# A change to a kernel

A Trainium2 kernel in raw Bass. Each change is traced through the code before it is run; then its result is given, and at the end why.

## The inputs

From the reference program:

~~~python
kernel_name = 'mk_early_fusion_d2_tok_img256_r4_1a2104'
~~~

The reference program's inputs, by name, type and shape:

~~~text
x: float32 [128, 1, 224, 224]
txt: float32 [128, 32, 64]
L0_tok_W: float32 [7, 64]
L0_tok_b: float32 [64]
L0_attn_ln_w: float32 [64]
L0_attn_ln_b: float32 [64]
L0_attn_Wu: float32 [64, 128]
L0_attn_bu: float32 [128]
L0_attn_Wv: float32 [64, 128]
L0_attn_bv: float32 [128]
L0_attn_Wbase: float32 [64, 128]
L0_attn_bbase: float32 [128]
L0_attn_q_w: float32 [1, 128]
L0_attn_q_b: float32 [1, 128]
L0_attn_k_w: float32 [1, 128]
L0_attn_k_b: float32 [1, 128]
L0_attn_w_rel: float32 [2047]
L0_attn_Wo: float32 [128, 64]
L0_attn_bo: float32 [64]
L0_ffn_hl_w: float32 [4, 16, 64]
L0_ffn_hl_b: float32 [4, 16]
L0_ffn_wq: float32 [4, 4, 16, 16]
L0_ffn_wk: float32 [4, 16, 16]
L0_ffn_wv: float32 [4, 16, 16]
L0_ffn_gate_w: float32 [4, 4, 64]
L0_ffn_gate_b: float32 [4, 4]
L0_ffn_ln_g: float32 [16]
L0_ffn_ln_b: float32 [16]
L0_ffn_fc1_w: float32 [16, 16]
L0_ffn_fc1_b: float32 [16]
L0_ffn_fc2_w: float32 [16, 16]
L0_ffn_fc2_b: float32 [16]
L0_ffn_fnorm_g: float32 [16]
L0_ffn_fnorm_b: float32 [16]
L0_ffn_fgate_w: float32 [4, 64]
L1_attn_Wk: float32 [64, 64]
L1_attn_Wv: float32 [64, 64]
L1_attn_Wr: float32 [64, 64]
L1_attn_Wo: float32 [64, 64]
L1_attn_Wk_ffn: float32 [64, 256]
L1_attn_Wv_ffn: float32 [256, 64]
L1_attn_Wr_ffn: float32 [64, 64]
L1_attn_g1: float32 [64]
L1_attn_b1: float32 [64]
L1_attn_g2: float32 [64]
L1_attn_b2: float32 [64]
L1_attn_spatial_decay: float32 [64]
L1_attn_spatial_first: float32 [64]
L1_ffn_Wr: float32 [64, 64]
L1_ffn_br: float32 [64]
L1_ffn_W1: float32 [64, 64, 128]
L1_ffn_b1: float32 [64, 128]
L1_ffn_W2: float32 [64, 128, 64]
L1_ffn_b2: float32 [64, 64]
~~~

## The kernel

This version passes the check below. Parts that the changes do not touch are left out, as marked.

~~~python
from contextlib import ExitStack
import numpy as np
import concourse.bass as bass
from concourse import mybir
F32 = mybir.dt.float32
BF16 = mybir.dt.bfloat16
U32 = mybir.dt.uint32
ALU = mybir.AluOpType
ACT = mybir.ActivationFunctionType
AX_X = mybir.AxisListType.X
ds = bass.ds
B, IMG, TXT, D = 128, 224, 32, 64
GRID = 8
NTOK = GRID * GRID + TXT
# ... lines 15 to 20 left out
NH, NE, DH = 4, 4, 16
NM = NH * NE
# ... lines 23 to 32 left out
def wait(eng, sem, value):
    if isinstance(value, int) and value <= 0:
        return
    eng.wait_ge(sem, value)
# ... lines 37 to 52 left out
class Link:
    def __init__(self, eng, sem, g, per, at=0):
        self.eng, self.sem, self.base, self.per, self.n = eng, sem, g * per + at, per - at, 0
    def __call__(self, ins):
        self.n += 1
        assert self.n <= self.per
        ins.then_inc(self.sem, 1)
        self.eng.wait_ge(self.sem, self.base + self.n)
def build(nc, t_in, out):
    ctx = ExitStack()
    with ctx:
        def sb(name, shape, dt=F32):
            return ctx.enter_context(nc.sbuf_tensor(name, shape, dt))
        def sem(name):
# ... lines 67 to 78 left out
        PS = ctx.enter_context(nc.psum_tensor("PS", [P, 8, 512], F32))
# ... lines 80 to 93 left out
        lo_, hi_ = slice(0, 64), slice(64, 128)
        every = slice(None)
# ... lines 96 to 139 left out
        f_wq = sb("f_wq", [P, 2, NE, P])
        f_wk = sb("f_wk", [P, 2, P])
        f_wv = sb("f_wv", [P, 2, D])
        f_gw = sb("f_gw", [P, 2, NH * NE])
# ... lines 144 to 147 left out
        for k in range(2):
            late_loads.append((f_hl[64 * k:64 * k + 64, k, :], t_in["t_hl_w"]))
            late_loads.append((f_fg[64 * k:64 * k + 64, k, :], t_in["t_fgate_w"]))
            for n in range(NH):
                rows = slice(64 * k + DH * n, 64 * k + DH * n + DH)
# ... lines 153 to 158 left out
        for n in range(NH):
            late_loads.append((f_gw[64 * (n % 2):64 * (n % 2) + 64, n // 2, NE * n:NE * n + NE],
# ... lines 161 to 168 left out
        f_gb = weight("f_gb", [1, G, NH * NE],
# ... lines 170 to 190 left out
        cmask = tabs("cmask", [NTOK, NE, NTOK // 2]).bitcast(BF16)
# ... lines 192 to 223 left out
        qF = tb("qF", [P, 2, NE, G * NTOK])
# ... lines 225 to 229 left out
        Pe = tx("Pe", [NTOK, 2, 2, NE * NTOK])
        negmax = tx("negmax", [NTOK, 2, 2, NE])
        PT = tx("PT", [NTOK, 2, NH, NE * NTOK])
        OTf = tx("OTf", [P, 2, NE * NTOK])
# ... lines 234 to 295 left out
        xb = te("xb", [P, 4, EB, D])
        wx = te("wx", [P, 4, EB, NHX + D])
        xT = te("xT", [D + 1, 2, EB * SLOT])
        hT = te("hT", [P, 2, EB * SLOT])
        yb = te("yb", [P, 2, EB, D])
        Y2g = te("Y2g", [NTOK, B * D])
        zt = sb("zt", [P, 1024])
        wpack = t_in["t_experts"]
        XD = nc.dram_tensor("routed_rows", (NBLK * SLOT, D), F32, kind="Internal").ap()
        YD = nc.dram_tensor("expert_rows", (NBLK * SLOT, D), F32, kind="Internal").ap()
        weights_in = sem("weights_in")
        late_in, zeros_set = sem("late_in"), sem("zeros_set")
        txt_in = sem("txt_in")
        img_in = [sem("img_in0"), sem("img_in1")]
        const_set, mask_set = sem("const_set"), sem("mask_set")
        rows_done, rows_kept = sem("rows_done"), sem("rows_kept")
        cols_done, cols_kept = sem("cols_done"), sem("cols_kept")
        wrep_done, gsel_done = sem("wrep_done"), sem("gsel_done")
        tok_done, tok_kept = sem("tok_done"), sem("tok_kept")
        tokT_done, tokT_kept = sem("tokT_done"), sem("tokT_kept")
        hank_done, rope_chain, rope_set = sem("hank_done"), sem("rope_chain"), sem("rope_set")
        ln_chain = sem("ln_chain")
        ln_var, ln_rstd, ln_xn = sem("ln_var"), sem("ln_rstd"), sem("ln_xn")
        ln_xT, ln_xF = sem("ln_xT"), sem("ln_xF")
        a_proj, a_silu = sem("a_proj"), sem("a_silu")
# ... lines 321 to 328 stand in the diff
        out_sem = sem("out_sem")
        (d_xr, d_lg, d_lgS, d_m8, d_i8, d_top, d_chain, d_diff, d_exp, d_oh, d_cnt, d_nblk, d_base, d_off, d_rank, d_rankS, d_slots, d_cmp, d_blkp, d_blk, zeros_out, scat, e_ones, e_xT, e_xTs, e_up, e_h, e_down, e_y, e_go, d_go, d_sum, d_comb) = map(sem, (
            "d_xr d_lg d_lgS d_m8 d_i8 d_top d_chain d_diff d_exp d_oh d_cnt d_nblk d_base d_off d_rank d_rankS d_slots d_cmp d_blkp d_blk zeros_out scat e_ones e_xT e_xTs e_up e_h e_down e_y e_go d_go d_sum d_comb").split())
        e_in = [sem(f"e_in{u}") for u in range(4)]
        e_st = [sem(f"e_st{u}") for u in range(2)]
        gath = [sem(f"gath{c}") for c in range(4)]
        block = ctx.enter_context(nc.Block())
        x_img = t_in["x"].rearrange("(g i) o (c p) w -> g p (i o c) w", i=G, c=2)
        def bank(i, parts, cols):
            return PS[0:parts, i, 0:cols]
        def hgroup(g):
            return H[:, ds(g * GC, GC)]
        def ln_sums(eng, g, u, k):
            c = ln_chain
            c0 = k * NG * 5 + g * 5
            v = hgroup(g).rearrange("p (b d) -> p b d", d=D)
            s = stat[0:NTOK, u, 0, 0:G]
            m = stat[0:NTOK, u, 1, 0:G]
            xcg, sqg = xc[0:NTOK, u, :], sq[0:NTOK, u, :]
            eng.tensor_reduce(s, v, AX_X, ALU.add).then_inc(c, 1)
            eng.wait_ge(c, c0 + 1)
            eng.tensor_scalar(m, s, -1.0 / D, None, ALU.mult).then_inc(c, 1)
            eng.wait_ge(c, c0 + 2)
            eng.tensor_tensor(xcg.rearrange("p (b d) -> p b d", d=D), v,
                              m.unsqueeze(2).broadcast_to([NTOK, G, D]), ALU.add).then_inc(c, 1)
# ... lines 354 to 396 left out
        def _(pe):
# ... lines 398 to 464 left out
            def a_scores(g, u):
                pe.wait_ge(a_rope, g + 1)
                wait(pe, a_kern, g)
                for b in range(G):
                    t = slice(b * NTOK, (b + 1) * NTOK)
                    mm = pe.matmul(PS[0:NTOK, K_, t], ka[:, u, t], qa[:, u, t], start=True, stop=True)
                mm.then_inc(a_qk_done, 1)
            def a_attend(g, u):
# ... lines 473 to 475 left out
                for b in range(G):
                    t = slice(b * NTOK, (b + 1) * NTOK)
# ... lines 478 to 504 left out
            def b_transpose(g, u):
                pe.wait_ge(ln_xn, NG + g + 1)
                wait(pe, b_vx, g)
                wait(pe, b_pad, g)
                to_features(xn[0:NTOK, u, :], F_).then_inc(ln_xT, 1)
            def b_heads(g, u):
                pe.wait_ge(ln_xF, NG + g + 1)
                pe.matmul(bank(F_, P, FC), f_hl[:, :, :].rearrange("p k d -> p (k d)"), xF[:, u, :],
                          start=True, stop=True).then_inc(b_sx, 1)
            def b_values(g, u):
                pe.wait_ge(b_sxF, g + 1)
                for q in range(2):
                    pe.matmul(PS[0:NTOK, F_, q * P:(q + 1) * P], sxF[:, u, q * NTOK:(q + 1) * NTOK],
                              f_wv[:, :, :].rearrange("p k d -> p (k d)"), start=True, stop=True)
                to_tokens(sxF[:, u, :], F_, GC).then_inc(b_vs, 1)
            def project(w, u, bk):
                for par in range(2):
                    o = PS[:, bk, 0:G * NTOK].rearrange("p (q r t) -> p q r t", q=2, r=2)[:, :, par, :]
                    mm = pe.matmul(o, w[:, par, :], sxF[:, u, :].rearrange("p (q t) -> p q t", q=2),
                                   start=True, stop=True)
                return mm
            def b_keys(g, u):
                wait(pe, b_gd, g - 2)
                project(f_wk, u, Q_).then_inc(b_k, 1)
            def b_query(e):
                def stage(g, u):
                    pe.wait_ge(b_kk, g + 1)
                    wait(pe, b_qk, g * NE + e)
                    project(f_wq[:, :, e, :], u, Q_).then_inc(b_q, 1)
                return stage
            def tokens(b):
                return slice(b * NTOK, (b + 1) * NTOK)
            def b_scores(b, p):
                def stage(g, u):
                    k = (g * G + b) * 2 + p
# ... lines 540 to 546 stand in the diff
                        for i in range(2):
                            rows = slice(32 * (2 * p + i), 32 * (2 * p + i) + DH)
                            mm = pe.matmul(PS[0:NTOK, i, e * NTOK:(e + 1) * NTOK], qF[rows, u, e, tokens(b)],
                                           kF[rows, u, tokens(b)], start=False, stop=True, skip_group_check=True)
                    mm.then_inc(b_s, 1)
                return stage
            def b_turn(b, p):
                def stage(g, u):
                    k = (g * G + b) * 2 + p
                    for i in range(2):
                        pe.wait_ge(b_exp, 2 * k + i + 1)
                        wait(pe, b_ptk, 2 * k - 1 + i)
                        for e in range(NE):
                            t = slice(e * NTOK, (e + 1) * NTOK)
                            mm = pe.transpose(PS[0:NTOK, T0_ + i, t], Pe[:, p, i, t], ident[0:NTOK, 0:NTOK])
                        mm.then_inc(b_pt, 1)
                return stage
            def b_attend(b):
                def stage(g, u):
                    pe.wait_ge(b_ptk, (g * G + b) * 4 + 4)
                    if b == 0:
                        pe.wait_ge(b_vx, g + 1)
                    wait(pe, b_o, g * G + b)
                    for n in range(NH):
                        mm = pe.matmul(PS[32 * n:32 * n + 32, O_, 0:NE * NTOK], Vx[:, u, b * NH + n, :], PT[:, b % 2, n, :],
                                       start=True, stop=True)
                    mm.then_inc(b_av, 1)
                return stage
            def b_back(b):
                def stage(g, u):
                    pe.wait_ge(b_avk, g * G + b + 1)
                    for e in range(NE):
                        mm = pe.transpose(PS[0:NTOK, O_, e * P:(e + 1) * P], OTf[:, b % 2, e * NTOK:(e + 1) * NTOK],
                                          ident[:, :])
                    mm.then_inc(b_bt, 1)
                return stage
            def b_outT(k):
                def stage(g, u):
                    pe.wait_ge(b_om, g * G + 2 * k + 2)
                    if k == 0:
                        pe.wait_ge(b_qk, (min(g + 3, NG) if isinstance(g, int) else g + 3) * NE)
                    else:
                        pe.wait_ge(b_oF, g * 2 + 1)
                    for c in range(4):
                        mm = pe.transpose(PS[:, Q_, c * NTOK:(c + 1) * NTOK],
                                          OT[:, u, 2 * k + c // 2, (c % 2) * P:(c % 2 + 1) * P], ident[0:NTOK, 0:NTOK])
                    mm.then_inc(b_oT, 1)
                return stage
            def b_gates(g, u):
                pe.wait_ge(b_oF, g * 2 + 2)
# ... lines 597 to 599 left out
                    for h in range(2):
                        mm = pe.matmul(PS[0:NTOK, Q_, b * NM:(b + 1) * NM], OF[:, b * 2 + h, :], f_gw[:, h, :],
                                       start=False, stop=True, skip_group_check=True)
                mm.then_inc(b_gate, 1)
            def b_fx(g, u):
                pe.wait_ge(b_hn, g + 1)
                wait(pe, b_wd, g)
                to_features(hn[:, :], Z_).then_inc(b_fxT, 1)
            def b_fc1s(g, u):
                pe.wait_ge(b_fxF, g + 1)
                pe.matmul(bank(Z_, P, FC), f_fc1[:, 0, :], fxF[:, :], start=True, stop=True).then_inc(b_fc1, 1)
            def b_fc2s(g, u):
                pe.wait_ge(b_h1, g + 1)
                pe.matmul(bank(Z_, P, FC), f_fc2[:, 0, :], h1[:, :], start=True, stop=True).then_inc(b_fc2, 1)
            def b_yTs(g, u):
                pe.wait_ge(b_y, g + 1)
                to_tokens(yF[:, :], Z_).then_inc(b_yT, 1)
            def b_foTs(g, u):
                pe.wait_ge(b_fo, g + 1)
                to_features(fo[:, :], Z_).then_inc(b_foT, 1)
            def b_fgates(g, u):
                pe.wait_ge(b_foF, g + 1)
                for q in range(2):
                    mm = pe.matmul(PS[0:NTOK, Z_, q * 2 * NH:(q + 1) * 2 * NH], foF[:, q * NTOK:(q + 1) * NTOK],
# ... lines 624 to 637 stand in the diff
                pe.wait_ge(ln_xn, 2 * NG + g + 1)
                wait(pe, ln_xF, 2 * NG + g)
                to_features(xn[0:NTOK, u, :], T_).then_inc(ln_xT, 1)
            def flat(w):
                return w[:, :, :].rearrange("p k d -> p (k d)")
            def c_kvr(g, u):
                pe.wait_ge(ln_xF, 2 * NG + g + 1)
                wait(pe, c_kvS, g)
                pe.matmul(PS[:, A_, 0:FC], flat(c_wk), xF[:, u, :], start=True, stop=True)
                pe.matmul(PS[:, A_, FC:2 * FC], flat(c_wv), xF[:, u, :], start=True, stop=True)
                pe.matmul(PS[:, R_, 0:FC], flat(c_wr), xF[:, u, :], start=True, stop=True).then_inc(c_kv, 1)
            def c_out(g, u):
                pe.wait_ge(c_sy, g + 1)
                wait(pe, c_x2, g)
                for q in range(2):
                    mm = pe.matmul(PS[0:NTOK, OO, q * P:(q + 1) * P], sy[:, q * NTOK:(q + 1) * NTOK], flat(c_wo),
                                   start=True, stop=True)
                mm.then_inc(c_wod, 1)
            def c_transpose2(g, u):
                pe.wait_ge(c_xn2, g + 1)
                wait(pe, c_h2F, g)
                to_features(xn2[:, u, :], T2).then_inc(c_xT2, 1)
            def c_mix(g, u):
                pe.wait_ge(c_h2F, g + 1)
# ... lines 662 to 736 left out
        def _(act):
# ... lines 738 to 749 left out
            for j in range(GRID):
                act.wait_ge(tok_done, j + 1)
                o = tokF[:, :].rearrange("p (b i j) -> p b i j", i=GRID, j=GRID)[:, :, :, j]
                act.activation(o, PS[:, 6 + j % 2, :].rearrange("p (b i) -> p b i", i=GRID), ACT.Identity,
                               bias=tokb[:, :]).then_inc(tok_kept, 1)
# ... lines 755 to 758 left out
            def a_features(g, u):
                act.wait_ge(ln_xT, g + 1)
                wait(act, a_proj, (g - 1) * 4)
                act.activation(xF[:, u, :], bank(T_, P, FC), ACT.Identity, bias=a_lnb[:, :],
                               scale=a_lnw[:, :]).then_inc(ln_xF, 1)
            def a_silus(g, u):
                wait(act, a_rope, g - 1)
                wait(act, a_uo, g - 1)
                for k, (bk, dst, bias) in enumerate(((B_, Bs, a_bb), (S_, Bw, a_bs), (U_, U, a_bu))):
                    act.wait_ge(a_proj, g * 4 + k + 1)
                    act.activation(dst[:, u, :], bank(bk, P, G * NTOK), ACT.Silu, bias=bias[:, :]).then_inc(a_silu, 1)
# ... lines 770 to 774 left out
            def copy_out(dst, src, **kw):
                return act.activation(dst, src, ACT.Identity, **kw)
            def b_features(g, u):
                act.wait_ge(ln_xT, NG + g + 1)
                copy_out(xF[:, u, :], bank(F_, P, FC)).then_inc(ln_xF, 1)
            def b_headF(g, u):
                act.wait_ge(b_sx, g + 1)
                copy_out(sxF[:, u, :], bank(F_, P, FC), bias=f_hlb[:, :]).then_inc(b_sxF, 1)
            def b_valuesV(g, u):
                act.wait_ge(b_vs, g + 1)
                act.wait_ge(b_pad, g + 1)
                wait(act, b_av, (g - 1) * G)
                copy_out(Vx[:, u, :, 0:DH], bank(F_, NTOK, GC).rearrange("p (n d) -> p n d", d=DH)).then_inc(b_vx, 1)
            def b_keysK(g, u):
                act.wait_ge(b_k, g + 1)
                wait(act, b_s, (g - 1) * 2 * G)
                act.activation(kF[:, u, :], bank(Q_, P, G * NTOK), ACT.Identity,
                               scale=float(DH) ** 0.5).then_inc(b_kk, 1)
            def b_queryQ(e):
                def stage(g, u):
                    act.wait_ge(b_q, g * NE + (e + 1))
                    wait(act, b_s, (g - 1) * 2 * G)
                    copy_out(qF[:, u, e, :], bank(Q_, P, G * NTOK)).then_inc(b_qk, 1)
                return stage
# ... lines 799 to 807 stand in the diff
                    wait(act, b_av, g * G + b - 1)
                    for i in range(2):
                        act.wait_ge(b_pt, ((g * G + b) * 2 + p) * 2 + i + 1)
                        copy_out(PT[:, b % 2, 2 * p + i, :], bank(T0_ + i, NTOK, NE * NTOK)).then_inc(b_ptk, 1)
                return stage
            def b_attendF(b):
                def stage(g, u):
                    act.wait_ge(b_av, g * G + b + 1)
                    wait(act, b_bt, g * G + b - 1)
                    copy_out(OTf[:, b % 2, :], bank(O_, P, NE * NTOK)).then_inc(b_avk, 1)
                return stage
            def b_outF(k):
                def stage(g, u):
                    wait(act, b_gate, g)
                    act.wait_ge(b_oT, g * 2 + k + 1)
                    copy_out(OF[:, 4 * k:4 * k + 4, :], bank(Q_, P, 4 * NTOK)
                             .rearrange("p (c t) -> p c t", c=4)).then_inc(b_oF, 1)
                return stage
            def b_gexp(g, u):
                act.wait_ge(b_gd, g + 1)
                act.activation(ge[:, :], gd[:, :], ACT.Exp).then_inc(b_ge, 1)
            def b_fxFs(g, u):
                act.wait_ge(b_fxT, g + 1)
                wait(act, b_y, g)
                copy_out(fxF[:, :], bank(Z_, P, FC)).then_inc(b_fxF, 1)
            def b_foFs(g, u):
                act.wait_ge(b_foT, g + 1)
                wait(act, b_fg, g)
                copy_out(foF[:, :], bank(Z_, P, FC)).then_inc(b_foF, 1)
            def b_wexp(g, u):
                act.wait_ge(b_wd, g + 1)
                act.activation(ge[:, 0:G * NH], gd[:, 0:G * NH], ACT.Exp).then_inc(b_we, 1)
            grouped(act, NG,
                    (1, b_features), (3, b_turned(3, 1)), (2, b_probs(0, 0)), (3, b_attendF(2)), (4, b_outF(0)),
# ... lines 842 to 851 stand in the diff
            def c_features(g, u):
                act.wait_ge(ln_xT, 2 * NG + g + 1)
                wait(act, c_kv, g - 1)
                act.activation(xF[:, u, :], bank(T_, P, FC), ACT.Identity, bias=c_b1[:, :], scale=c_g1[:, :]).then_inc(ln_xF, 1)
            def c_kvs(g, u):
                act.wait_ge(c_kv, g + 1)
                wait(act, c_sy, g - 1)
                copy_out(kS[:, u, :], PS[:, A_, 0:FC])
                copy_out(ukS[:, u, :], PS[:, A_, 0:FC], bias=c_u[:, :])
                copy_out(vS[:, u, :], PS[:, A_, FC:2 * FC])
                act.activation(rS[:, u, :], PS[:, R_, 0:FC], ACT.Tanh, scale=0.5).then_inc(c_kvS, 1)
            def c_exps(g, u):
                act.wait_ge(c_arg, g + 1)
                wait(act, c_sy, g)
                act.activation(ex[:, :, :], arg[:, :, :], ACT.Exp).then_inc(c_exp, 1)
            def c_features2(g, u):
                act.wait_ge(c_xT2, g + 1)
                wait(act, c_ff, g)
                act.activation(h2F[:, :], bank(T2, P, FC), ACT.Identity, bias=c_b2[:, :], scale=c_g2[:, :]).then_inc(c_h2F, 1)
            def c_relu2(g, u):
                act.wait_ge(c_ff, g + 1)
                wait(act, c_vfd, g)
                wait(act, c_h, g)
                act.activation(kr[:, :, :], PS[:, K0:K1 + 1, 0:G * NTOK], ACT.Relu).then_inc(c_krS, 1)
# ... lines 876 to 890 left out
            act.activation(TV[:, 1, :], TV[:, 1, :], ACT.Exp).then_inc(d_exp, 1)
# ... lines 892 to 901 left out
        def _(pool):
# ... lines 903 to 914 left out
            pool.affine_select(out=cmask[:, :, :], in_=cmask[:, :, :], compare_op=ALU.is_ge, fill=-1e30, base=0,
                               pattern=[[0, NE], [-1, NTOK]], channel_multiplier=1).then_inc(mask_set, 1)
# ... lines 917 to 924 left out
            def a_kparts(g, u):
                pool.wait_ge(a_silu, g * 4 + 2)
                wait(pool, a_rope, g - 1)
                for dst, src, tab in ((ka, Bs, rk[0]), (kb, Bw, rk[1])):
                    pool.tensor_tensor(dst[:, u, :].rearrange("p (b t) -> p b t", b=G),
                                       src[:, u, :].rearrange("p (b t) -> p b t", b=G),
                                       tab[:, :].unsqueeze(1).broadcast_to([P, G, NTOK]), ALU.mult).then_inc(a_kpart, 1)
# ... lines 932 to 938 left out
            def b_pads(b):
                def stage(g, u):
                    pool.wait_ge(b_o, g * G + b + 1)
                    pool.wait_ge(b_pad, g + 1)
                    o = OT[:, u, b, :].rearrange("p (n e d) -> p n e d", n=NH, e=NE)
                    m = padm[:, u, b * D:(b + 1) * D].rearrange("p (n d) -> p n d", n=NH)
                    pool.tensor_tensor(o, o, m.unsqueeze(2).broadcast_to([NTOK, NH, NE, DH]),
                                       ALU.mult).then_inc(b_om, 1)
                return stage
            def b_weigh(g, u):
                pool.wait_ge(b_gs, g + 1)
                wait(pool, b_pw1, g)
                pool.tensor_tensor(M1[:, :].rearrange("p (m d) -> p m d", d=DH),
                                   OT[:, u, :, :].rearrange("p b (m d) -> p (b m) d", d=DH),
                                   gs[:, :].unsqueeze(2).broadcast_to([NTOK, G * NM, DH]), ALU.mult).then_inc(b_m1, 1)
            def b_pow1(g, u):
                pool.wait_ge(b_pw1, g + 1)
                pool.tensor_tensor(hst[:, 3, :], hst[:, 2, :], mhalf[0:NTOK, :], ALU.pow).then_inc(b_r1, 1)
            def b_pow2(g, u):
                pool.wait_ge(b_pw2, g + 1)
                pool.tensor_tensor(hst[:, 3, :], hst[:, 2, :], mhalf[0:NTOK, :], ALU.pow).then_inc(b_r2, 1)
            grouped(pool, NG, (0, b_power), (3, b_pads(2)), (5, b_pow2), (3, b_pads(3)), (4, b_weigh), (4, b_pow1),
                    (2, b_pads(0)), (2, b_pads(1)))
            pool.wait_ge(b_h, NG)
# ... lines 963 to 997 left out
        def _(dve):
# ... lines 999 to 1027 left out
            def a_norm(g, u):
                dve.wait_ge(ln_rstd, g + 1)
                wait(dve, ln_xT, g - 1)
                dve.tensor_tensor(xn[0:NTOK, u, :].rearrange("p (b d) -> p b d", d=D),
                                  xc[0:NTOK, u, :].rearrange("p (b d) -> p b d", d=D),
                                  rstd[0:NTOK, u, 0:G].unsqueeze(2).broadcast_to([NTOK, G, D]),
                                  ALU.mult).then_inc(ln_xn, 1)
            def a_ropes(g, u):
                def v(t):
                    return t[:, u, :].rearrange("p (b t) -> p b t", b=G)
                def tab(t):
                    return t[:, :].unsqueeze(1).broadcast_to([P, G, NTOK])
# ... lines 1040 to 1052 left out
            def a_kernel(g, u):
                dve.wait_ge(a_qk_done, g + 1)
                wait(dve, a_av, g - 1)
                dve.scalar_tensor_tensor(za[0:NTOK, u, :].rearrange("p (b t) -> p b t", b=G),
                                         bank(K_, NTOK, G * NTOK).rearrange("p (b t) -> p b t", b=G), 1.0 / mpe,
                                         biasT[:, :].unsqueeze(1).broadcast_to([NTOK, G, NTOK]),
# ... lines 1059 to 1070 left out
            grouped(dve, NG, (2, a_ropes), (0, a_ln), (2, a_kernel), (0, a_norm), (2, a_gate), (2, a_residual))
            dve.wait_ge(a_h, NG)
            O_, F_, Q_, Z_ = 4, 5, 6, 7
            def b_ln(g, u):
                wait(dve, ln_rstd, NG + g - 1)
                ln_sums(dve, g, u, 1)
                dve.tensor_scalar(stat[0:NTOK, u, 2, 0:G], stat[0:NTOK, u, 0, 0:G], 1.0 / D, EPS5,
                                  ALU.mult, ALU.add).then_inc(ln_var, 1)
            def b_norm(g, u):
                dve.wait_ge(ln_rstd, NG + g + 1)
                wait(dve, ln_xT, NG + g - 1)
                dve.tensor_tensor(xn[0:NTOK, u, :].rearrange("p (b d) -> p b d", d=D),
                                  xc[0:NTOK, u, :].rearrange("p (b d) -> p b d", d=D),
                                  rstd[0:NTOK, u, 0:G].unsqueeze(2).broadcast_to([NTOK, G, D]),
                                  ALU.mult).then_inc(ln_xn, 1)
            def b_padmask(g, u):
                dve.wait_ge(b_vs, g + 1)
                wait(dve, b_om, (g - 1) * G)
                if isinstance(g, int) and g == 0:
                    dg = bass.AP(PS, PS[0:NTOK, F_, GC:GC + 1].offset,
                                 [[8 * 512, NTOK], [D + DH, NH], [1, DH]])
                    dve.tensor_copy(resid.rearrange("p (n d) -> p n d", n=NH), dg)
                dve.tensor_scalar(padm[:, u, :], PS[0:NTOK, F_, GC:2 * GC], 0.0, None,
                                  ALU.not_equal).then_inc(b_pad, 1)
            def b_maxima(b, p):
# ... lines 1096 to 1110 stand in the diff
                    o = bank(O_, NTOK, 512).rearrange("p (e n j) -> p e n j", e=NE, n=NH)
                    den = oden[:, :].rearrange("p (e n) -> p e n", e=NE)
                    dve.wait_ge(b_bt, g * G + b + 1)
                    dve.reciprocal(den, o[:, :, :, DH]).then_inc(b_den, 1)
                    dve.wait_ge(b_den, g * G + b + 1)
                    if b == 0:
                        wait(dve, b_m1, g - 1)
                    dve.tensor_tensor(OT[:, u, b, :].rearrange("p (n e d) -> p e n d", n=NH, e=NE), o[:, :, :, 0:DH],
                                      den.unsqueeze(3).broadcast_to([NTOK, NE, NH, DH]), ALU.mult).then_inc(b_o, 1)
                return stage
            def groups_of(t, n):
                return t.rearrange("p (m d) -> p m d", m=n)
            def wide(s, n, w):
                return s.unsqueeze(2).broadcast_to([NTOK, n, w])
            NS = G * NH
            def b_gate1(g, u):
                dve.wait_ge(b_gate, g + 1)
                z = groups_of(bank(Q_, NTOK, G * NM), NS)
                link = Link(dve, b_chain4, g, 12, 0)
                link(dve.tensor_reduce(gst[:, 0, :], z, AX_X, ALU.max))
                dve.tensor_tensor(groups_of(gd[:, :], NS), z, wide(gst[:, 0, :], NS, NE), ALU.subtract).then_inc(b_gd, 1)
            def b_gate2(g, u):
                dve.wait_ge(b_ge, g + 1)
                wait(dve, b_m1, g)
                link = Link(dve, b_chain4, g, 12, 1)
                link(dve.tensor_reduce(gst[:, 1, :], groups_of(ge[:, :], NS), AX_X, ALU.add))
                link(dve.reciprocal(gst[:, 2, :], gst[:, 1, :]))
                dve.tensor_tensor(groups_of(gs[:, :], NS), groups_of(ge[:, :], NS), wide(gst[:, 2, :], NS, NE),
                                  ALU.mult).then_inc(b_gs, 1)
# ... lines 1140 to 1146 left out
            def head_ln_end(dst, gain, shift, link):
                def row(w):
                    return w[:, :].unsqueeze(1).broadcast_to([NTOK, NS, DH])
# ... lines 1150 to 1152 left out
            def b_mix(g, u):
                dve.wait_ge(b_m1, g + 1)
                link = Link(dve, b_chain4, g, 12, 3)
                m = M1[:, :].rearrange("p (s e d) -> p s d e", s=NS, e=NE)
                link(dve.tensor_reduce(groups_of(hm[:, :], NS), m, AX_X, ALU.add))
                link(dve.tensor_tensor(hm[:, :].rearrange("p (b d) -> p b d", b=G), hm[:, :].rearrange("p (b d) -> p b d", b=G),
                                       resid[:, :].unsqueeze(1).broadcast_to([NTOK, G, D]), ALU.add))
                head_ln_sums(groups_of(hm[:, :], NS), link).then_inc(b_pw1, 1)
            def b_hns(g, u):
                dve.wait_ge(b_r1, g + 1)
                link = Link(dve, b_chain4, g, 12, 10)
                head_ln_end(hn[:, :], f_aff[0], f_aff[1], link).then_inc(b_hn, 1)
            def b_h1s(g, u):
                dve.wait_ge(b_fc1, g + 1)
                dve.tensor_scalar(pmF[:, :], fxF[:, :], 0.0, None, ALU.not_equal)
                link = Link(dve, b_chain5, g, 15, 0)
                link(dve.tensor_scalar(h1[:, :], bank(Z_, P, FC), f_b1[:, 0:1], 0.0, ALU.add, ALU.max))
                dve.tensor_tensor(h1[:, :], h1[:, :], pmF[:, :], ALU.mult).then_inc(b_h1, 1)
            def b_ys(g, u):
                dve.wait_ge(b_fc2, g + 1)
                link = Link(dve, b_chain5, g, 15, 1)
                link(dve.scalar_tensor_tensor(yF[:, :], bank(Z_, P, FC), f_b2[:, 0:1], pmF[:, :], ALU.add, ALU.mult))
                dve.tensor_tensor(yF[:, :], yF[:, :], fxF[:, :], ALU.add).then_inc(b_y, 1)
            def b_ln2(g, u):
                dve.wait_ge(b_yT, g + 1)
                link = Link(dve, b_chain5, g, 15, 2)
                head_ln_sums(groups_of(bank(Z_, NTOK, GC), NS), link).then_inc(b_pw2, 1)
            def b_fos(g, u):
                dve.wait_ge(b_r2, g + 1)
                link = Link(dve, b_chain5, g, 15, 7)
                head_ln_end(fo[:, :], f_aff[2], f_aff[3], link).then_inc(b_fo, 1)
            def b_w1(g, u):
                dve.wait_ge(b_fg, g + 1)
                z = groups_of(bank(Z_, NTOK, NS), G)
                link = Link(dve, b_chain5, g, 15, 9)
                link(dve.tensor_reduce(gst[:, 0, 0:G], z, AX_X, ALU.max))
                link(dve.tensor_tensor(groups_of(gd[:, 0:NS], G), z, wide(gst[:, 0, 0:G], G, NH), ALU.subtract))
                dve.sem_inc(b_wd, 1)
            def b_w2(g, u):
                dve.wait_ge(b_we, g + 1)
                link = Link(dve, b_chain5, g, 15, 11)
                link(dve.tensor_reduce(gst[:, 1, 0:G], groups_of(ge[:, 0:NS], G), AX_X, ALU.add))
                link(dve.reciprocal(gst[:, 2, 0:G], gst[:, 1, 0:G]))
                link(dve.tensor_tensor(groups_of(gst[:, 3, :], G), groups_of(ge[:, 0:NS], G),
                                       wide(gst[:, 2, 0:G], G, NH), ALU.mult))
                link(dve.tensor_tensor(groups_of(hs[:, :], NS), groups_of(fo[:, :], NS), wide(gst[:, 3, :], NS, DH), ALU.mult))
                dve.tensor_tensor(hgroup(g), hgroup(g), hs[:, :], ALU.add).then_inc(b_h, 1)
            grouped(dve, NG,
                    (2, b_maxima(0, 0)), (5, b_h1s), (0, b_ln),
# ... lines 1202 to 1209 stand in the diff
            T_, A_, R_, OO, T2, K0, K1, ZZ = range(8)
            link = Link(dve, c_tab, 0, 5)
            first = c_start[:, :].rearrange("p (q t) -> p q t", q=2)[:, :, 0]
            link(dve.memset(c_start[:, :], 0.0))
            link(dve.memset(first, -1e38))
            link(dve.tensor_scalar(c_w[:, :], c_w[:, :], 1.0 / NTOK, None, ALU.mult))
            link(dve.tensor_scalar(c_u[:, :], c_u[:, :], 1.0 / NTOK, None, ALU.mult))
            dve.memset(Os[:, 0:1], -1e38).then_inc(tab_set, 1)
            dve.memset(Qs[:, 0:1], 0.0).then_inc(tab_set, 1)
            dve.memset(Ns[:, 0:1], 0.0).then_inc(tab_set, 1)
            link(dve.tensor_scalar(c_decay[:, :], c_start[:, :], c_w[:, 0:1], None, ALU.add))
            dve.wait_ge(tab_set, 3)
            def rows_of(t):
                return t.rearrange("p (b d) -> p b d", d=D)
            def c_ln(g, u):
                wait(dve, ln_rstd, 2 * NG + g - 1)
                ln_sums(dve, g, u, 2)
                s_ = stat[0:NTOK, u, 0, 0:G]
                dve.tensor_scalar(stat[0:NTOK, u, 2, 0:G], s_, 1.0 / D, EPS5, ALU.mult, ALU.add)
                dve.tensor_scalar(stat[0:NTOK, u, 2, G:2 * G], s_, (1 + EPS5) / D, EPS5 * EPS5,
                                  ALU.mult, ALU.add).then_inc(ln_var, 1)
            def c_norm(g, u):
                dve.wait_ge(ln_rstd, 2 * NG + g + 1)
                wait(dve, ln_xT, 2 * NG + g - 1)
                for dst, k, done in ((xn[0:NTOK, u, :], G, ln_xn), (X1[:, u, :], 0, c_x1)):
                    dve.tensor_tensor(rows_of(dst), rows_of(xc[0:NTOK, u, :]),
                                      rstd[0:NTOK, u, k:k + G].unsqueeze(2).broadcast_to([NTOK, G, D]),
# ... lines 1237 to 1265 left out
            def c_resid(g, u):
# ... lines 1267 to 1277 left out
                link(dve.tensor_tensor(c3, v, m_.unsqueeze(2).broadcast_to([NTOK, G, D]), ALU.add))
# ... lines 1279 to 1281 left out
            def c_norm2(g, u):
                dve.wait_ge(c_rstd2, g + 1)
                wait(dve, c_xT2, g - 1)
                dve.tensor_tensor(rows_of(xn2[:, u, :]), rows_of(hc2[:, u, :]),
                                  hst2[:, u, G:2 * G].unsqueeze(2).broadcast_to([NTOK, G, D]), ALU.mult).then_inc(c_xn2, 1)
# ... lines 1287 to 1300 left out
            def d_norm(g, u):
# ... lines 1302 to 1304 left out
                dve.tensor_tensor(rows_of(xn[0:NTOK, u, :]), rows_of(xc[0:NTOK, u, :]),
                                  rstd[0:NTOK, u, 0:G].unsqueeze(2).broadcast_to([NTOK, G, D]), ALU.mult).then_inc(ln_xn, 1)
# ... lines 1307 to 1324 left out
            iota = d_iota[:, 0:NX].unsqueeze(1).broadcast_to([NTOK, B, NX])
            link = Link(dve, d_chain, 0, D_LINKS)
            for k, oh in enumerate((OH1, OH2)):
                link(dve.tensor_tensor(seq(oh[:, :]), TI[:, k, :].unsqueeze(2).broadcast_to([NTOK, B, NX]), iota, ALU.is_equal))
# ... lines 1329 to 1343 left out
            dve.tensor_tensor(seq(OD[0:NX, :]), cnt[:, 2, :].unsqueeze(2).broadcast_to([NX, B, NX]),
                              ident[0:NX, 0:NX].unsqueeze(1).broadcast_to([NX, B, NX]), ALU.mult).then_inc(d_off, 1)
# ... lines 1346 to 1369 left out
            for c in range(B // CH):
                dve.wait_ge(gath[c], 16 * 2 * CH)
                t = slice(c * CH * D, (c + 1) * CH * D)
                gate = [TV[:, k, c * CH:(c + 1) * CH].unsqueeze(2).broadcast_to([NTOK, CH, D]) for k in range(2)]
# ... lines 1374 to 1406 left out
def kernel(**inputs):
# ... lines 1408 to 1411 left out
    turned = {"t_hl_w": ("L0_ffn_hl_w", (2, 0, 1), (D, D)), "t_fgate_w": ("L0_ffn_fgate_w", (1, 0), (D, NH)),
              "t_wq": ("L0_ffn_wq", (0, 3, 1, 2), (NH, DH, NE, DH)), "t_wk": ("L0_ffn_wk", (0, 2, 1), (NH, DH, DH)),
              "t_wv": ("L0_ffn_wv", (0, 2, 1), (NH, DH, DH)), "t_fc1_w": ("L0_ffn_fc1_w", (1, 0), (DH, DH)),
              "t_fc2_w": ("L0_ffn_fc2_w", (1, 0), (DH, DH)), "t_gate_w": ("L0_ffn_gate_w", (0, 2, 1), (NH, NE * DH, NE))}
# ... lines 1416 to 1431 left out
~~~

## The check

Each version is built for the chip and then run in the instruction-level simulator with its race detector on. The run must end, and the outputs must be finite and agree with the reference within bounds. A version can fail by a data race, a semaphore race, a deadlock, NaN or inf, wrong values, a read of memory that it has not written, or a refusal by the build. The simulator fills memory that was never written with NaN and refuses most reads of bytes that still belong to an earlier tile.

## Change 1, to the kernel above

~~~diff
--- before.py
+++ after.py
@@ -321,8 +321,8 @@
         a_rope, a_kpart, a_ropec = sem("a_rope"), sem("a_kpart"), sem("a_ropec")
         a_qk_done, a_kern, a_kernc = sem("a_qk_done"), sem("a_kern"), sem("a_kernc")
         a_av, a_uo, a_wo_done, a_h = sem("a_av"), sem("a_uo"), sem("a_wo_done"), sem("a_h")
-        (b_sx, b_sxF, b_vs, b_vx, b_pad, b_k, b_kk, b_q, b_qk, b_s, b_max, b_sub, b_exp, b_pt, b_ptk, b_av, b_avk, b_bt, b_den, b_o, b_om, b_oT, b_oF, b_gate, b_gd, b_ge, b_gs, b_m1, b_pw1, b_r1, b_hn, b_fxT, b_fxF, b_fc1, b_h1, b_fc2, b_y, b_yT, b_pw2, b_r2, b_fo, b_foT, b_foF, b_fg, b_wd, b_we, b_h, b_chain4, b_chain5) = map(sem, (
-            "b_sx b_sxF b_vs b_vx b_pad b_k b_kk b_q b_qk b_s b_max b_sub b_exp b_pt b_ptk b_av b_avk b_bt b_den b_o b_om b_oT b_oF b_gate b_gd b_ge b_gs b_m1 b_pw1 b_r1 b_hn b_fxT b_fxF b_fc1 b_h1 b_fc2 b_y b_yT b_pw2 b_r2 b_fo b_foT b_foF b_fg b_wd b_we b_h b_chain4 b_chain5").split())
+        (b_sx, b_sxF, b_vs, b_vx, b_pad, b_k, b_kk, b_q, b_qk, b_s, b_max, b_exp, b_pt, b_ptk, b_av, b_avk, b_bt, b_den, b_o, b_om, b_oT, b_oF, b_gate, b_gd, b_ge, b_gs, b_m1, b_pw1, b_r1, b_hn, b_fxT, b_fxF, b_fc1, b_h1, b_fc2, b_y, b_yT, b_pw2, b_r2, b_fo, b_foT, b_foF, b_fg, b_wd, b_we, b_h, b_chain4, b_chain5) = map(sem, (
+            "b_sx b_sxF b_vs b_vx b_pad b_k b_kk b_q b_qk b_s b_max b_exp b_pt b_ptk b_av b_avk b_bt b_den b_o b_om b_oT b_oF b_gate b_gd b_ge b_gs b_m1 b_pw1 b_r1 b_hn b_fxT b_fxF b_fc1 b_h1 b_fc2 b_y b_yT b_pw2 b_r2 b_fo b_foT b_foF b_fg b_wd b_we b_h b_chain4 b_chain5").split())
         (c_kv, c_kvS, c_chain, c_arg, c_exp, c_sy, c_wod, c_x1, c_x2, c_var2, c_rstd2, c_xn2, c_xT2, c_h2F, c_ff, c_krS, c_kkS, c_r2S, c_vfd, c_fc, c_h, tab_set) = map(sem, (
             "c_kv c_kvS c_chain c_arg c_exp c_sy c_wod c_x1 c_x2 c_var2 c_rstd2 c_xn2 c_xT2 c_h2F c_ff c_krS c_kkS c_r2S c_vfd c_fc c_h tab_set").split())
         c_tab = sem("c_tab")
@@ -540,7 +540,7 @@
                     if b == 0 and p == 0:
                         pe.wait_ge(b_qk, (g + 1) * NE)
                     for i in range(2):
-                        wait(pe, b_sub, 2 * k - 1 + i)
+                        wait(pe, b_exp, 2 * k - 1 + i)
                         pe.matmul(bank(i, NTOK, NE * NTOK), identb[:, :], cmask[:, :, :].rearrange("p e t -> p (e t)"),
                                   start=True, stop=True)
                     for e in range(NE):
@@ -624,14 +624,14 @@
                                    f_fg[:, :, :].rearrange("p k n -> p (k n)"), start=True, stop=True)
                 mm.then_inc(b_fg, 1)
             grouped(pe, NG,
-                    (1, b_transpose), (2, b_scores(0, 0)), (3, b_turn(3, 1)), (3, b_attend(2)), (5, b_fc2s), (4, b_outT(0)),
-                    (2, b_scores(0, 1)), (2, b_turn(0, 0)), (3, b_back(2)), (5, b_yTs), (4, b_outT(1)),
-                    (1, b_heads), (2, b_scores(1, 0)), (2, b_turn(0, 1)), (3, b_attend(3)), (4, b_gates),
+                    (1, b_transpose), (2, b_scores(0, 0)), (3, b_turn(3, 1)), (3, b_attend(2)), (4, b_outT(0)),
+                    (2, b_scores(0, 1)), (2, b_turn(0, 0)), (5, b_fc2s), (3, b_back(2)), (4, b_outT(1)),
+                    (1, b_heads), (2, b_scores(1, 0)), (2, b_turn(0, 1)), (5, b_yTs), (3, b_attend(3)), (4, b_gates),
                     (2, b_scores(1, 1)), (2, b_turn(1, 0)), (3, b_back(3)),
                     (1, b_values), (2, b_scores(2, 0)), (2, b_turn(1, 1)), (2, b_attend(0)), (1, b_keys),
-                    (5, b_foTs), (2, b_scores(2, 1)), (1, b_query(0)), (2, b_turn(2, 0)), (2, b_back(0)),
-                    (5, b_fgates), (1, b_query(1)), (2, b_scores(3, 0)), (2, b_turn(2, 1)), (2, b_attend(1)), (1, b_query(2)),
-                    (4, b_fx), (2, b_scores(3, 1)), (2, b_turn(3, 0)), (1, b_query(3)), (2, b_back(1)), (4, b_fc1s))
+                    (2, b_scores(2, 1)), (1, b_query(0)), (2, b_turn(2, 0)), (5, b_foTs), (2, b_back(0)),
+                    (1, b_query(1)), (2, b_scores(3, 0)), (2, b_turn(2, 1)), (5, b_fgates), (2, b_attend(1)), (1, b_query(2)),
+                    (2, b_scores(3, 1)), (2, b_turn(3, 0)), (4, b_fx), (1, b_query(3)), (2, b_back(1)), (4, b_fc1s))
             pe.wait_ge(b_h, NG)
             T_, A_, R_, OO, T2, K0, K1, ZZ = range(8)
             def c_transpose(g, u):
@@ -799,9 +799,13 @@
             def b_probs(b, p):
                 def stage(g, u):
                     k = (g * G + b) * 2 + p
+                    wait(act, b_pt, 2 * k - 2)
                     for i in range(2):
-                        act.wait_ge(b_sub, 2 * k + i + 1)
-                        act.activation(Pe[:, p, i, :], Pe[:, p, i, :], ACT.Exp).then_inc(b_exp, 1)
+                        act.wait_ge(b_max, 2 * k + i + 1)
+                        for e in range(NE):
+                            t = slice(e * NTOK, (e + 1) * NTOK)
+                            a = act.activation(Pe[:, p, i, t], PS[0:NTOK, i, t], ACT.Exp, bias=negmax[:, p, i, e:e + 1])
+                        a.then_inc(b_exp, 1)
                 return stage
             def b_turned(b, p):
                 def stage(g, u):
@@ -842,10 +846,10 @@
                     (2, b_turned(0, 0)), (2, b_probs(0, 1)), (4, b_outF(1)),
                     (1, b_headF), (2, b_turned(0, 1)), (2, b_probs(1, 0)), (3, b_attendF(3)),
                     (2, b_turned(1, 0)), (2, b_probs(1, 1)), (4, b_gexp),
-                    (1, b_valuesV), (2, b_turned(1, 1)), (2, b_probs(2, 0)), (2, b_attendF(0)), (1, b_keysK),
-                    (5, b_foFs), (1, b_queryQ(0)), (2, b_turned(2, 0)), (2, b_probs(2, 1)),
+                    (2, b_turned(1, 1)), (2, b_probs(2, 0)), (2, b_attendF(0)), (1, b_keysK),
+                    (1, b_valuesV), (1, b_queryQ(0)), (2, b_turned(2, 0)), (5, b_foFs), (2, b_probs(2, 1)),
                     (1, b_queryQ(1)), (2, b_turned(2, 1)), (2, b_probs(3, 0)), (2, b_attendF(1)), (1, b_queryQ(2)),
-                    (5, b_wexp), (4, b_fxFs), (2, b_turned(3, 0)), (2, b_probs(3, 1)), (1, b_queryQ(3)))
+                    (2, b_turned(3, 0)), (4, b_fxFs), (5, b_wexp), (2, b_probs(3, 1)), (1, b_queryQ(3)))
             act.wait_ge(b_h, NG)
             act.wait_ge(tab_set, 3)
             T_, A_, R_, OO, T2, K0, K1, ZZ = range(8)
@@ -1096,15 +1100,10 @@
                 def stage(g, u):
                     k = (g * G + b) * 2 + p
                     dve.wait_ge(b_s, k + 1)
-                    wait(dve, b_pt, 2 * k - 2)
+                    wait(dve, b_exp, 2 * k - 2)
                     for i in range(2):
                         dve.tensor_reduce(negmax[:, p, i, :], bank(i, NTOK, NE * NTOK)
                                           .rearrange("p (e t) -> p e t", e=NE), AX_X, ALU.max, negate=True).then_inc(b_max, 1)
-                    for i in range(2):
-                        dve.wait_ge(b_max, 2 * k + i + 1)
-                        dve.tensor_tensor(Pe[:, p, i, :].rearrange("p (e t) -> p e t", e=NE),
-                                          bank(i, NTOK, NE * NTOK).rearrange("p (e t) -> p e t", e=NE),
-                                          negmax[:, p, i, :].unsqueeze(2).broadcast_to([NTOK, NE, NTOK]), ALU.add).then_inc(b_sub, 1)
                 return stage
             def b_outs(b):
                 def stage(g, u):
@@ -1202,8 +1201,8 @@
                     (2, b_maxima(0, 1)), (5, b_ys), (3, b_outs(2)),
                     (2, b_maxima(1, 0)), (5, b_ln2),
                     (2, b_maxima(1, 1)), (0, b_norm), (4, b_gate1), (3, b_outs(3)),
-                    (2, b_maxima(2, 0)), (4, b_gate2), (5, b_fos),
-                    (2, b_maxima(2, 1)), (1, b_padmask), (4, b_mix), (2, b_outs(0)),
+                    (2, b_maxima(2, 0)), (1, b_padmask), (4, b_gate2), (5, b_fos),
+                    (2, b_maxima(2, 1)), (4, b_mix), (2, b_outs(0)),
                     (2, b_maxima(3, 0)), (5, b_w1), (4, b_hns),
                     (2, b_maxima(3, 1)), (5, b_w2), (2, b_outs(1)))
             dve.wait_ge(b_h, NG)
~~~

### Trace

1. Hunks in order.
- Semaphore list: `b_sub` leaves both the tuple and the name string.
- PE `b_scores`: the wait before the mask matmul into banks 0 and 1 moves from `b_sub` to `b_exp`.
- PE order: `b_fc2s`, `b_yTs`, `b_foTs`, `b_fgates`, `b_fx` each move later (bank Z_ = 7).
- ACT `b_probs`: it now waits `b_pt` and `b_max`, then runs four Exp instructions per i from PSUM bank i, bias `negmax`, into `Pe`.
- ACT order: `b_valuesV` goes after `b_keysK`; `b_foFs`, `b_fxFs`, `b_wexp` move later.
- DVE `b_maxima`: the wait becomes `b_exp`, and the subtract pass with its `b_max` self-wait and `b_sub` increments goes.
- DVE order: `b_padmask` moves from after `b_maxima(2, 1)` to after `b_maxima(2, 0)`.

2. Names. Does anything still use `b_sub`? Its three printed users (PE wait, ACT wait, DVE increment) are all replaced. The tuple and the string drop the same name at the same position, between `b_max` and `b_exp`, so the mapping stays aligned. Left-out lines cannot be checked.

3. Banks 0 and 1, PE rewrite against readers. `wait(pe, b_exp, 2 * k - 1 + i)`; each `b_probs` adds 2.
- k=0: values -1 and 0, skipped; nothing of this phase has read the banks.
- k=1: i=0 needs 1, i=1 needs 2, which are the two increments of k=0.
- k=9: 17 and 18, the two of k=8.
The DVE reduce of bank i also has to be finished. Exp waits `act.wait_ge(b_max, 2 * k + i + 1)`, so `b_exp` carries that order. The increment sits on the fourth Exp only. The Trainium skill's PSUM page calls the ScalarE queue strict FIFO and says engine-attached updates fire on completion, so the fourth one's increment follows the earlier three on that engine.

4. Bank collisions. Could DVE and ACT read the same bank at once? Reduce i=0 finishes and raises `b_max`; Exp then reads bank 0 while reduce i=1 reads bank 1. Different banks. PE may start the bank 0 mask while ACT reads bank 1, again different. The score matmuls that alternate banks come after both waits in program order. No pair overlaps.

5. `Pe` reuse. `wait(act, b_pt, 2 * k - 2)`: slot p was last used at k-2, whose `b_turn` raises `b_pt` to 2(k-2)+2 = 2k-2. k=0 and 1 skip; k=2 needs 2; k=9 needs 16. Every transpose that read the slot is done. The consumer waits `b_exp, 2 * k + i + 1`, the fourth Exp of that i, so all 384 columns are written.

6. `negmax` reuse. DVE writes slot p at k; ACT read it at k-2. `wait(dve, b_exp, 2 * k - 2)` is the full count through k-2. The value read as bias is ordered by `b_max`, one increment per i, from one engine in order. The old `b_pt` wait protected `Pe` from DVE; DVE no longer writes it, and ACT took that wait over.

7. Operand legality and values. The bias `negmax[:, p, i, e:e + 1]` is a [96,1] per-partition pointer, input is PSUM on 96 partitions, output is SBUF: all allowed for ScalarE. Exp of x + (-max) with scale 1 is the former subtract and Exp in one affine. Masked entries near -1e30 fall to 0; `is_ge` with channel minus t keeps the diagonal, so no row is wholly masked. No NaN source appears.

8. Deadlock, first part of tick T (group g = T minus the offset; the body of `grouped` is left out, listed order per tick is taken). PE: `scores(0,0)`, `turn(3,1)`, `attend(2)`, `outT(0)`, then `scores(0,1)` needs `probs(0,0)`. ACT ahead of that has `b_features` (needs the transpose, first on PE) and `turned(3,1)` (needs `turn(3,1)`). `maxima(0,0)` is first on DVE. It proceeds.
`turn(0,0)` then `fc2s` needs `h1s`, DVE's second item. `scores(1,0)` needs `probs(0,1)`: ACT ahead of it has `attendF(2)`, `outF(0)`, `turned(0,0)`, all fed by earlier PE items; DVE reaches `maxima(0,1)` through `b_ln`. `yTs` needs `ys`, which needs `fc2s`, earlier on PE.

9. Middle of the tick. `scores(1,1)` needs `probs(1,0)`, behind `outF(1)`, `headF`, `turned(0,1)`: PE issued `outT(1)`, `heads`, `turn(0,1)` earlier. DVE reaches `maxima(1,0)` after `outs(2)`, fed by `back(2)`. `scores(2,0)` needs `probs(1,1)`, and `maxima(1,1)` follows `ln2`, fed by `yTs`. `maxima(2,0)` follows `gate1` and `outs(3)`, fed by `gates` and `back(3)`.

10. Moved `b_padmask`, g = T-1. It waits `b_vs, g + 1`: `b_values` precedes `scores(2,0)` on PE, so it is issued. It waits `b_om, (g - 1) * G`: this includes `pads(3)` of group T-3 in the same tick. Pool runs `pads(2)`, `pow2`, `pads(3)`; `pow2` needs `ln2` and `pads(3)` needs `outs(3)`, both ahead of the new position on DVE. Is it blocked at T=1? There g=0, the wait is skipped.
`b_valuesV` waits `b_pad, g + 1`, which needs only DVE through `maxima(2,0)`. Bank F_ is kept from a DVE/ACT overlap by that wait, and the next transpose waits `b_vx` and `b_pad`. `attend(0)` needs `b_vx` of group T-2, from the prior tick.

11. Later tick. `scores(2,1)` needs `probs(2,0)`, behind `turned(1,1)`, with `turn(1,1)` earlier on PE. `keys` needs `gate1`; `query(0)` needs `keysK`. ACT then does `valuesV`, `queryQ(0)`, `turned(2,0)`, `foFs`: PE reaches `turn(2,0)` and `foTs`; `fos` sits before `maxima(2,1)` and needs `gexp` (through `gate2`) and `pow2`, both done. `scores(3,0)` needs `probs(2,1)`, after `foFs`, whose `foTs` is earlier. `attend(1)` needs `outs(0)`, after `mix`, which needs Pool's `weigh`, which needs `gate2`. `back(0)` is already issued.
`fx` needs `hns` and `b_wd`: `w1` needs `fgates`, earlier on PE. ACT `fxFs` comes after `turned(3,0)`, PE having `fx` right after `turn(3,0)`. `wexp` needs `w1`; `w2` needs `wexp`, before `probs(3,1)`. `query(3)` needs `queryQ(2)`, and `queryQ(3)` is last. No cycle.

12. Bank Z_ and shared `gd`/`ge`. Each Z_ write still waits its predecessor's reader: `fc1`←`b_fxF`, `fc2`←`b_h1`, `yT`←`b_y`, `foT`←`b_fo`, `fg`←`b_foF`, `fx`←`b_wd`. The order of `gate1`, `gate2`, `w1`, `w2` on DVE is unchanged; `gexp` still precedes `wexp`, and `wexp` waits `b_wd`, which comes after `mix` has waited on Pool's use of `gate2`. Moving the stages cannot expose these.

13. Weighing. The riskiest new access is the ACT read of banks 0 and 1 straight after the DVE reduce, closed by `wait(pe, b_exp, 2 * k - 1 + i)` and `act.wait_ge(b_max, 2 * k + i + 1)`. The counts match at all trips traced and the orders have no cycle. What remains is the unseen body of `grouped`. The forecast is a pass.

Verdict before the run: it passes the check (chance of passing: 89 in 100).

### Result

The version passed the check. It also gave the right result on a Trainium2 chip.

## Why change 1 passed

A near version deadlocked:

~~~text
DeadlockException: Deadlock detected!
simulate(): machine quiescent with 43 timeline(s) still parked — deadlock:
  core 0 I-10702: parked on SemWait { wait: SyncWait { sync_type: semaphore, id: 148, ant_name: Some("b_s"), wait_mode: sem_ge_imm, wait_value: Some(6), wait_reg: None }, receive_overhead_ns: 11 }
  core 0 I-1742: parked on SemWait { wait: SyncWait { sync_type: semaphore, id: 150, ant_name: Some("b_exp"), wait_mode: sem_ge_imm, wait_value: Some(9), wait_reg: None }, receive_overhead_ns: 29 }
[cut]
~~~

From that version to this one (the hunks that bear on the fault; one other is left out):

~~~diff
--- before.py
+++ after.py
@@ -847,8 +847,8 @@
                     (1, b_headF), (2, b_turned(0, 1)), (2, b_probs(1, 0)), (3, b_attendF(3)),
                     (2, b_turned(1, 0)), (2, b_probs(1, 1)), (4, b_gexp),
-                    (1, b_valuesV), (2, b_turned(1, 1)), (2, b_probs(2, 0)), (2, b_attendF(0)), (1, b_keysK),
-                    (5, b_foFs), (1, b_queryQ(0)), (2, b_turned(2, 0)), (2, b_probs(2, 1)),
+                    (2, b_turned(1, 1)), (2, b_probs(2, 0)), (2, b_attendF(0)), (1, b_keysK),
+                    (1, b_valuesV), (1, b_queryQ(0)), (2, b_turned(2, 0)), (5, b_foFs), (2, b_probs(2, 1)),
                     (1, b_queryQ(1)), (2, b_turned(2, 1)), (2, b_probs(3, 0)), (2, b_attendF(1)), (1, b_queryQ(2)),
-                    (5, b_wexp), (4, b_fxFs), (2, b_turned(3, 0)), (2, b_probs(3, 1)), (1, b_queryQ(3)))
+                    (2, b_turned(3, 0)), (4, b_fxFs), (5, b_wexp), (2, b_probs(3, 1)), (1, b_queryQ(3)))
             act.wait_ge(b_h, NG)
             act.wait_ge(tab_set, 3)
@@ -1202,6 +1202,6 @@
                     (2, b_maxima(1, 0)), (5, b_ln2),
                     (2, b_maxima(1, 1)), (0, b_norm), (4, b_gate1), (3, b_outs(3)),
-                    (2, b_maxima(2, 0)), (4, b_gate2), (5, b_fos),
-                    (2, b_maxima(2, 1)), (1, b_padmask), (4, b_mix), (2, b_outs(0)),
+                    (2, b_maxima(2, 0)), (1, b_padmask), (4, b_gate2), (5, b_fos),
+                    (2, b_maxima(2, 1)), (4, b_mix), (2, b_outs(0)),
                     (2, b_maxima(3, 0)), (5, b_w1), (4, b_hns),
                     (2, b_maxima(3, 1)), (5, b_w2), (2, b_outs(1)))
~~~

The new dependency is that PE refills banks 0 and 1 only after ACT: `wait(pe, b_exp, 2 * k - 1 + i)`. Before, it waited on `b_sub`, which DVE raised inside `b_maxima`, so the refill did not wait for ACT's Exp of phase k-1.

The weak spot is `b_scores(2, 1)`. For g=0, k=5 it needs `b_exp` 9, raised by `b_probs(2, 0)`. The near version lists `(1, b_valuesV)` ahead of that stage on ACT, and `b_valuesV` waits for `b_pad`. DVE raises `b_pad` in `b_padmask`, listed there after `b_maxima(2, 1)`, which for k=5 waits for `b_s` 6. Only `b_scores(2, 1)` supplies that, so the three engines form a ring.

The message prints `b_exp` 9 and `b_s` 6, matching the PE and DVE edges. ACT's park at `b_pad` is likely; that part of the message is cut.

The passing version breaks the ring twice. `b_padmask` now follows `b_maxima(2, 0)`, and `b_valuesV` comes after `b_probs(2, 0)` and `b_keysK`. Either move alone removes an edge of this ring, but no run of either alone is shown. In the original kernel the same order was safe because `b_sub` came from DVE's `b_maxima(2, 0)`. The deciding rule, that each engine's stages run in listed order, is read from the lists, since the body of `grouped` is left out; the parked values in the message fit it.

The trace in hindsight. The forecast was right. Steps 10 and 11 decided it: the `b_pad` wait of `b_valuesV` needs DVE only through `b_maxima(2, 0)` and the `b_padmask` right after it, and `b_probs(2, 0)` sits behind `turned(1,1)`, fed by an earlier PE stage. Recounted: k=9 needs `b_exp` 17 and 18 on PE, and 16 for `b_pt`; 4 times 96 gives 384 columns. Steps 8 to 11 rested on the left-out body of `grouped`, taken as listed order per tick; the pass and the near version's parked values agree with that reading. Step 2 left hidden uses of `b_sub` open, and the successful build and run settle it.

To carry over. When a buffer-reuse wait moves from one engine's semaphore to another's, check every stage listed ahead of the new producer on its engine, and follow that stage's waits until none leads back to the waiting stage.
